# A limit on how many indirect scatters the GpSimd queue keeps in flight, for token rows and for expert result rows

A Trainium2 kernel in raw Bass, reviewed for correctness before it was run.

## The reference

~~~python
import numpy as np
import jax
import jax.numpy as jnp
def _softmax(x, axis=-1):
    return jax.nn.softmax(x, axis=axis)
def _gelu(x):
    return jax.nn.gelu(x, approximate=True)
def _silu(x):
    return jax.nn.silu(x)
def _sigmoid(x):
    return jax.nn.sigmoid(x)
def _layernorm(x, axis=-1, eps=1e-05):
    m = jnp.mean(x, axis=axis, keepdims=True)
    v = jnp.var(x, axis=axis, keepdims=True)
    return (x - m) / jnp.sqrt(v + eps)
def _scatter_add(tgt, idx, src, axis=0):
    return tgt.at[idx].add(src)
def _segment_sum(src, seg, n):
    return jax.ops.segment_sum(src, seg, n)
kernel_name = 'mk_seq_postln_d1_jaxref_r8_3d1109'
def setup_inputs(seed: int=0):
    np.random.seed(seed)
    _w = jnp.asarray
    def _L0_attn_setup():
        import jax, jax.numpy as jnp
        import numpy as np
        NUM_HEADS = 16
        CHUNK = 64
        RMS_EPS = 1.1920928955078125e-07
        def _forward(x, w_in, w_out):
            B, S, D = x.shape
            H, hd, C = (NUM_HEADS, D // NUM_HEADS, CHUNK)
            proj = x @ w_in.T
            q, k, v, a, g = jnp.split(proj, 5, axis=-1)
            rs = lambda t: t.reshape(B, S, H, hd)
            q, k, v, a, g = map(rs, (q, k, v, a, g))
            q = q * jax.lax.rsqrt(jnp.mean(q * q, axis=-1, keepdims=True) + RMS_EPS)
            k = jnp.tanh(k)
            a = jnp.clip(jax.nn.sigmoid(a + 2.0), 0.6, 0.9995)
            u = k * v
            NC = S // C
            a_r = a.reshape(B, NC, C, H, hd).transpose(1, 0, 2, 3, 4)
            u_r = u.reshape(B, NC, C, H, hd).transpose(1, 0, 2, 3, 4)
            def step(state, au):
                a_c, u_c = au
                prefix = jnp.cumprod(a_c, axis=1)
                acc = jnp.cumsum(u_c / jnp.maximum(prefix, 1e-06), axis=1)
                states = prefix * (state[:, None] + acc)
                return (states[:, -1], states)
            state0 = jnp.zeros((B, H, hd), dtype=jnp.float32)
            _, mem = jax.lax.scan(step, state0, (a_r, u_r))
            memory = mem.transpose(1, 0, 2, 3, 4).reshape(B, S, H, hd)
            gate = jax.nn.sigmoid(g)
            y = gate * (q * memory) + (1.0 - gate) * v
            return y.reshape(B, S, D) @ w_out.T
        key = jax.random.key(seed)
        k1, k2, k3 = jax.random.split(key, 3)
        B, S, D = (2, 512, 256)
        x = jax.random.normal(k1, (B, S, D), dtype=jnp.float32)
        w_in = jax.random.normal(k2, (5 * D, D), dtype=jnp.float32) * 0.02
        w_out = jax.random.normal(k3, (D, D), dtype=jnp.float32) * 0.02
        return {'x': x, 'w_in': w_in, 'w_out': w_out}
    _L0_attn_in = _L0_attn_setup()
    def _L0_ffn_setup():
        import jax, jax.numpy as jnp
        import numpy as np
        B, S, H = (2, 64, 256)
        E, I, K = (64, 176, 6)
        NS = 2
        SH_I = I * NS
        key = jax.random.key(seed)
        ks = jax.random.split(key, 6)
        s = 0.02
        return {'hidden_states': jax.random.normal(ks[0], (B, S, H), jnp.float32), 'gate_w': jax.random.normal(ks[1], (E, H), jnp.float32) * s, 'experts_w1': jax.random.normal(ks[2], (E, I, H), jnp.float32) * s, 'experts_w2': jax.random.normal(ks[3], (E, H, I), jnp.float32) * s, 'shared_gate_up': jax.random.normal(ks[4], (2 * SH_I, H), jnp.float32) * s, 'shared_down': jax.random.normal(ks[5], (H, SH_I), jnp.float32) * s}
    _L0_ffn_in = _L0_ffn_setup()
    _d = {'L0_attn_x': _L0_attn_in['x'], 'L0_attn_w_in': _L0_attn_in['w_in'], 'L0_attn_w_out': _L0_attn_in['w_out'], 'L0_ffn_gate_w': _L0_ffn_in['gate_w'], 'L0_ffn_experts_w1': _L0_ffn_in['experts_w1'], 'L0_ffn_experts_w2': _L0_ffn_in['experts_w2'], 'L0_ffn_shared_gate_up': _L0_ffn_in['shared_gate_up'], 'L0_ffn_shared_down': _L0_ffn_in['shared_down']}
    _x0 = _d['L0_attn_x']
    _d['L0_attn_x'] = jax.random.normal(jax.random.fold_in(jax.random.key(seed), 1), (4, 256, 256), dtype=_x0.dtype)
    del _x0
    return _d
def reference(L0_attn_x, L0_attn_w_in, L0_attn_w_out, L0_ffn_gate_w, L0_ffn_experts_w1, L0_ffn_experts_w2, L0_ffn_shared_gate_up, L0_ffn_shared_down):
    def _L0_attn_ref(x, w_in, w_out):
        import jax, jax.numpy as jnp
        import numpy as np
        NUM_HEADS = 16
        CHUNK = 64
        RMS_EPS = 1.1920928955078125e-07
        def _forward(x, w_in, w_out):
            B, S, D = x.shape
            H, hd, C = (NUM_HEADS, D // NUM_HEADS, CHUNK)
            proj = x @ w_in.T
            q, k, v, a, g = jnp.split(proj, 5, axis=-1)
            rs = lambda t: t.reshape(B, S, H, hd)
            q, k, v, a, g = map(rs, (q, k, v, a, g))
            q = q * jax.lax.rsqrt(jnp.mean(q * q, axis=-1, keepdims=True) + RMS_EPS)
            k = jnp.tanh(k)
            a = jnp.clip(jax.nn.sigmoid(a + 2.0), 0.6, 0.9995)
            u = k * v
            NC = S // C
            a_r = a.reshape(B, NC, C, H, hd).transpose(1, 0, 2, 3, 4)
            u_r = u.reshape(B, NC, C, H, hd).transpose(1, 0, 2, 3, 4)
            def step(state, au):
                a_c, u_c = au
                prefix = jnp.cumprod(a_c, axis=1)
                acc = jnp.cumsum(u_c / jnp.maximum(prefix, 1e-06), axis=1)
                states = prefix * (state[:, None] + acc)
                return (states[:, -1], states)
            state0 = jnp.zeros((B, H, hd), dtype=jnp.float32)
            _, mem = jax.lax.scan(step, state0, (a_r, u_r))
            memory = mem.transpose(1, 0, 2, 3, 4).reshape(B, S, H, hd)
            gate = jax.nn.sigmoid(g)
            y = gate * (q * memory) + (1.0 - gate) * v
            return y.reshape(B, S, D) @ w_out.T
        return _forward(x, w_in, w_out)
    def _L0_ffn_ref(hidden_states, gate_w, experts_w1, experts_w2, shared_gate_up, shared_down):
        import jax, jax.numpy as jnp
        import numpy as np
        B, S, H = (2, 64, 256)
        E, I, K = (64, 176, 6)
        NS = 2
        SH_I = I * NS
        orig_shape = hidden_states.shape
        x = hidden_states.reshape(-1, orig_shape[-1])
        router_logits = x @ gate_w.T
        probs = jax.nn.softmax(router_logits, axis=-1)
        topk_w, topk_idx = jax.lax.top_k(probs, K)
        topk_w = topk_w / jnp.sum(topk_w, axis=-1, keepdims=True)
        combine = jnp.sum(jax.nn.one_hot(topk_idx, E, dtype=x.dtype) * topk_w[..., None], axis=1)
        h = jax.nn.silu(jnp.einsum('th,eih->tei', x, experts_w1))
        y = jnp.einsum('tei,ehi->teh', h, experts_w2)
        routed_out = jnp.einsum('teh,te->th', y, combine)
        gu = x @ shared_gate_up.T
        g, u = jnp.split(gu, 2, axis=-1)
        shared_out = jax.nn.silu(g) * u @ shared_down.T
        return (routed_out + shared_out).reshape(orig_shape)
    x = L0_attn_x
    x = _layernorm(x + _L0_attn_ref(x, L0_attn_w_in, L0_attn_w_out), axis=-1)
    x = _layernorm(x + _L0_ffn_ref(x, L0_ffn_gate_w, L0_ffn_experts_w1, L0_ffn_experts_w2, L0_ffn_shared_gate_up, L0_ffn_shared_down), axis=-1)
    return x
_drawn_inputs = setup_inputs
def setup_inputs(seed=0):
    import zlib
    import numpy as np
    out = dict(_drawn_inputs(seed))
    spreads = {}
    factors = {'L0_ffn_gate_w': 3.082,
     'L0_ffn_experts_w1': 2.815,
     'L0_ffn_experts_w2': 2.81,
     'L0_ffn_shared_gate_up': 2.845,
     'L0_ffn_shared_down': 2.843}
    for name, (base, spread) in spreads.items():
        noise = np.random.default_rng([zlib.crc32(name.encode()), seed]).standard_normal(out[name].shape)
        drawn = base * np.exp(spread * noise) if base else spread * noise
        out[name] = jnp.asarray(drawn.astype(out[name].dtype))
    for name, factor in factors.items():
        out[name] = (out[name] * factor).astype(out[name].dtype)
    return out
~~~

## The kernel before

This version passed the check below.

Parts that the change does not touch are left out, as marked.

~~~python
from contextlib import ExitStack
import concourse.bass as bass
from concourse import mybir
P = 128
F32 = mybir.dt.float32
BF16 = mybir.dt.bfloat16
U32 = mybir.dt.uint32
I32 = mybir.dt.int32
ALU = mybir.AluOpType
ACT = mybir.ActivationFunctionType
AX_X = mybir.AxisListType.X
B, S, D = 4, 256, 256
T = B * S
TT = T // P
TB = S // P
DC = D // P
HEADS, HD, CHUNK = 16, 16, 64
E, I, K = 64, 176, 6
IH = I // 2
SI = 2 * I
SM = [128, 128, 96]
UNITS = [(n, b * S, (b + 1) * S) for b in range(B) for n in range(3)]
RMS_EPS, LN_EPS = 1.1920928955078125e-07, 1e-5
W = DC * S
LANE = 2 * HEADS
PMIN, PMAX = 1e-6, 1e6
XC, XV, XI, XS, XW = D, D + E, D + E + 8, D + E + 14, D + E + 16
TOP = 2 * E * P
MISS = 8192.0
CHOSEN = 1024.0
BIG = 3.0e38
U = 8
UP = U // 2
WP = 12
GROUPS = [1, 1] + [2] * 13 + [1] * 4
IA, IB = P, I - P
ODD = 64
HP = 2 * P + P
G = 4
ONE, ALL = 16, 16 * TT
NEAR = [1, 2, 4, 6]
NEAR_END = 10
FIELD = 4
EARLY = 2
C_ID, C_TRI, C_ONE = 0, 128, 256
C_BASE = 384
C_OWN = C_BASE + E
C_IDS = C_OWN + E
C_HS = C_IDS + TT * 8
C_HX = C_HS + DC * LANE
C_TWO, C_EPS, C_RMS = C_HX + 2 * P, C_HX + 2 * P + 1, C_HX + 2 * P + 2
C_NEAR = C_HX + 2 * P + 4
C_FIELD = C_NEAR + 4
C_END = C_FIELD + 4
KQ, KK, KV, KA, KG = 0, 1, 2, 3, 4
BK, BV, BA, BG = 1, 2, 3, 4
QIN = (0, 6, 7, 4)
QOUT = (0, 0, 6, 4)
def build(nc, x_tok, x_t, w_in, w_out, gate, w1, w2, gu, down, const, out):
    rows_dram = nc.dram_tensor("slot_rows", [E * P, XW], F32).ap()
    part_dram = nc.dram_tensor("part_rows", [T * K, D], F32).ap()
    with ExitStack() as ctx:
        def sb(name, shape, dt=F32):
            return ctx.enter_context(nc.sbuf_tensor(name, shape, dt))
        def sem(name):
            return ctx.enter_context(nc.semaphore(name))
        bank = [ctx.enter_context(nc.psum_tensor(f"bank{i}", [P, 512], F32)) for i in range(8)]
# ... lines 68 to 114 left out
        TD = TT * D
# ... lines 116 to 134 left out
        far_n = sb("far_n", [16, 1], I32)
        near_c = sb("near_c", [16, len(NEAR)])
        near_s = sb("near_s", [16, 1])
        near_n = sb("near_n", [16, 1], I32)
# ... lines 139 to 141 left out
        ident = cst[:, C_ID:C_ID + P]
        x_loaded = [sem(f"x_loaded{b}") for b in range(B)]
        k_loaded = [sem(f"k_loaded{i}") for i in range(5)]
        loaded = [sem(f"loaded{i}") for i in range(8)]
        LX, LWOUT, LGATE, LGU, LDN, LCST, LDN2, LX0 = range(8)
        warm = sem("warm")
        zero_ready = sem("zero_ready")
        rows_zeroed = sem("rows_zeroed")
        tri_ready = sem("tri_ready")
        q_ready = sem("q_ready")
        q_squared = sem("q_squared")
        q_copied = sem("q_copied")
        sumsq_ready = sem("sumsq_ready")
        msq_ready = sem("msq_ready")
        rsq_ready = sem("rsq_ready")
        qscale_ready = sem("qscale_ready")
        qn_ready = sem("qn_ready")
        a_made = sem("a_made")
        k_made = sem("k_made")
        v_made = sem("v_made")
        g_made = sem("g_made")
        a_kept = sem("a_kept")
        k_kept = sem("k_kept")
        v_kept = sem("v_kept")
        g_kept = sem("g_kept")
        kv_ready = sem("kv_ready")
        gated_q_ready = sem("gated_q_ready")
        gated_v_ready = sem("gated_v_ready")
        y_ready = sem("y_ready")
        attn_ready = sem("attn_ready")
        attn_used = sem("attn_used")
        var_ready = sem("var_ready")
        rstd_ready = sem("rstd_ready")
        x1_ready = sem("x1_ready")
        x1t_ready = sem("x1t_ready")
        x1t_copied = sem("x1t_copied")
        logit_ready = sem("logit_ready")
        ntop_ready = sem("ntop_ready")
        exp_ready = sem("exp_ready")
        mask_ready = sem("mask_ready")
        rank_ready = sem("rank_ready")
        rank_used = sem("rank_used")
        slot_ready = sem("slot_ready")
        scattered = [sem(f"scattered{k}") for k in range(6)]
        sh_gu_ready = sem("sh_gu_ready")
        sh_silu_ready = sem("sh_silu_ready")
        sh_h_ready = sem("sh_h_ready")
        sh_y_ready = sem("sh_y_ready")
        sh_y_used = sem("sh_y_used")
        cnt_ready = sem("cnt_ready")
        meta_ready = sem("meta_ready")
        ends_ready = sem("ends_ready")
        ends_turned = sem("ends_turned")
        far_known = sem("far_known")
        near_known = sem("near_known")
        put_issued = sem("put_issued")
        landed = sem("landed")
        w_ready = [sem(f"w_ready{u}") for u in range(WP)]
        xg_ready = [sem(f"xg_ready{u}") for u in range(UP)]
        put = [sem(f"put{u}") for u in range(U)]
        found_ready = sem("found_ready")
        xt_ready = sem("xt_ready")
        xt_copied = sem("xt_copied")
        h_ready = sem("h_ready")
        silu_ready = sem("silu_ready")
        ymm_ready = sem("ymm_ready")
        y_copied = sem("y_copied")
        routed_done = sem("routed_done")
        over_zero = sem("over_zero")
        over_zidx = sem("over_zidx")
        over_loaded = sem("over_loaded")
        over_h = sem("over_h")
        over_silu = sem("over_silu")
        over_ymm = sem("over_ymm")
        over_added = sem("over_added")
        over_step = sem("over_step")
        sp_turn = sem("sp_turn")
        parts_loaded = [sem(f"parts_loaded{i}") for i in range(7)]
        parts_used = sem("parts_used")
        fvar_ready = sem("fvar_ready")
        fstd_ready = sem("fstd_ready")
        scale_ready = sem("scale_ready")
        fin_ready = sem("fin_ready")
        fin_last = sem("fin_last")
        out_stored = sem("out_stored")
        dstep = sem("dstep")
        block = ctx.enter_context(nc.Block())
        @block.sync
        def _(sp):
            for kind in (KA, KK, KQ, KV, KG):
                sp.dma_start(win[:, kind], w_in[kind].rearrange("p (c n) -> p c n", c=DC)).then_inc(k_loaded[kind], 16)
                if kind == KK:
                    sp.dma_start(cst[:], const).then_inc(loaded[LCST], 16)
            tokens = x_tok.rearrange("(t p) d -> p t d", p=P)
            sp.dma_start(wout[:], w_out.rearrange("(c p) n -> p c n", p=P)).then_inc(loaded[LWOUT], 16)
            sp.dma_start(xtok[:, 0:TB], tokens[:, 0:TB]).then_inc(loaded[LX0], 16)
            sp.dma_start(gatew[:], gate.rearrange("(c p) n -> p c n", p=P)).then_inc(loaded[LGATE], 16)
            sp.wait_ge(zero_ready, 1)
            sp.dma_start(rows_dram.rearrange("(p n u) w -> p n (u w)", p=P, u=U),
                         xg[:].rearrange("p u w -> p (u w)")[:, None, :].broadcast_to([P, E // U, U * XW])
                         ).then_inc(rows_zeroed, 16)
            sp.dma_start(xtok[:, TB:TT], tokens[:, TB:TT]).then_inc(loaded[LX], 16)
            sp.dma_start(guw[:], gu.rearrange("(c p) n -> p c n", p=P)).then_inc(loaded[LGU], 16)
            sp.dma_start(downw[:, 0:2, :], down[0:2 * P].rearrange("(c p) n -> p c n", p=P)).then_inc(loaded[LDN], 16)
            sp.dma_start(downw[0:SM[2], 2, :], down[2 * P:SI]).then_inc(loaded[LDN2], 16)
            def load_weights(j):
                sp.dma_start(w1r[j % WP], w1[j * P:(j + 1) * P, :]).then_inc(w_ready[j % WP], 16)
                sp.dma_start(w2r[j % WP], w2[j * P:(j + 1) * P, :]).then_inc(w_ready[j % WP], 16)
            def load_rows(j):
                u = 2 * j % U
                sp.dma_start(xg[:, u:u + 2, :], rows_dram[2 * j * P:2 * (j + 1) * P, :].rearrange("(n p) w -> p n w", p=P)
                             ).then_inc(xg_ready[j % UP], 16)
            for j in range(WP - 2):
                if j == WP - 4:
                    for made in (a_made, k_made, v_made, g_made):
                        sp.wait_ge(made, B)
                load_weights(j)
            need = {}
            def load_need(k):
                lowest = sum(1 << FIELD * g for g in range(len(NEAR)))
                word = sp.value_load(near_n[8 + k:9 + k, 0:1], min_val=lowest, max_val=lowest * (ALL // ONE))
                for g in range(len(NEAR)):
                    field = word << FIELD if g == 0 else word >> FIELD * (g - 1)
                    need[k, g] = sp.to_reg(field & (15 * ONE))
            def wait_slots(j):
                if j == 0:
                    sp.wait_ge(near_known, 1)
                    load_need(2)
                    load_need(3)
                    for k in range(2):
                        sp.wait_ge(scattered[k], ALL)
                if j == 2:
                    load_need(4)
                    load_need(5)
                if j in NEAR:
                    for k in range(2, min(2 * j + 2, K)):
                        sp.wait_ge(scattered[k], need[k, NEAR.index(j)])
                if j == NEAR_END:
                    for k in range(2, K):
                        sp.wait_ge(scattered[k], ALL)
            for j in range(UP):
                wait_slots(j)
                load_rows(j)
            for j in range(UP, E // 2):
                sp.wait_ge(xt_ready, j - UP + 1)
                sp.wait_ge(found_ready, (2 * (j - UP) + 1) // G + 1)
                wait_slots(j)
                load_rows(j)
                if WP - 2 <= j + 2 < E // 2:
                    if j + 2 < WP:
                        sp.wait_ge(sh_y_used, TT)
                    else:
                        sp.wait_ge(ymm_ready, j + 2 - WP + 1)
                    load_weights(j + 2)
            sp.wait_ge(meta_ready, 1)
            over = sp.value_load(meta[0:1, 0:1], min_val=0, max_val=1)
            with sp.If(over > 0):
                sp.wait_ge(ymm_ready, E // 2)
                with sp.Fori(0, E // 2) as n:
                    sp.dma_start(w1r[0], w1[bass.ds(n * P, P), :]).then_inc(over_loaded, 16)
                    sp.dma_start(w2r[0], w2[bass.ds(n * P, P), :]).then_inc(over_loaded, 16)
                    sp.wait_ge(over_ymm, 2 * TT * n + 2 * TT)
                    sp.sem_inc(sp_turn, 1)
                sp.wait_ge(routed_done, 1)
            rows = part_dram.rearrange("(k p t) d -> k p (t d)", k=K, p=P)
            sp.wait_ge(far_known, 1)
            sp.wait_ge(ymm_ready, E // 2 - WP + 4)
            for k in range(K):
                if k < EARLY:
                    sp.wait_ge(landed, sp.value_load(far_n[k:k + 1, 0:1], min_val=1, max_val=E))
                else:
                    for e in range(E - K + k - (U - 1 if k == EARLY else 0), E - K + k + 1):
                        sp.wait_ge(put[e % U], 16 * (e // U + 1))
                if k == K - 1:
                    sp.wait_ge(parts_used, 1)
                for h in range(2 if k == K - 1 else 1):
                    n = TD // 2 if k == K - 1 else TD
                    sp.dma_start(parts[k][:, h * n:(h + 1) * n], rows[k][:, h * n:(h + 1) * n]
                                 ).then_inc(parts_loaded[k + h], 16)
            for t in range(TT):
                if t < TT - 1:
                    sp.wait_ge(fin_ready, t + 1)
                else:
                    sp.wait_ge(fin_last, 1)
                sp.dma_start(out[t * P:(t + 1) * P, :], base[:, t, :]).then_inc(out_stored, 16)
            sp.wait_ge(out_stored, 16 * TT)
        @block.gpsimd
        def _(pool):
            nc.gpsimd.memset(xg[:], 0.0).then_inc(zero_ready, 1)
            last_slot = pool.to_reg(E * P - 1)
            last_row = pool.to_reg(T * K - 1)
            def gates(b):
                i = b % 2
                pool.wait_ge(k_kept, b + 1)
                pool.wait_ge(v_kept, b + 1)
                nc.gpsimd.tensor_tensor(kk[i], kk[i], vv[i], ALU.mult).then_inc(kv_ready, 1)
                pool.wait_ge(g_kept, 2 * b + 2)
                nc.gpsimd.tensor_tensor(og[i], og[i], vv[i], ALU.mult).then_inc(gated_v_ready, 1)
                pool.wait_ge(qn_ready, 1 if b == 0 else B)
                nc.gpsimd.tensor_tensor(gg[i], gg[i], qn[b], ALU.mult).then_inc(gated_q_ready, 1)
            def spread(t, k):
                n = t * K + k
                nc.gpsimd.indirect_dma_start(rows_dram, bass.IndirectOffsetOnAxis(ap=slot[:, n:n + 1], axis=0),
                                             x1[:, t, :], None, bounds_check=last_slot, oob_is_err=False
                                             ).then_inc(scattered[k], 16)
            gates(0)
            gates(1)
            pool.wait_ge(rows_zeroed, 16)
            LOW = 4
            pool.wait_ge(slot_ready, 1)
            for k in range(K):
                spread(0, k)
            for k in range(LOW):
                spread(1, k)
            pool.wait_ge(slot_ready, 2)
            for k in range(LOW):
                spread(2, k)
                spread(3, k)
            for t in (1, 2):
                for k in range(LOW, K):
                    spread(t, k)
            pool.wait_ge(slot_ready, 3)
            for k in range(LOW):
                spread(4, k)
                spread(5, k)
            spread(3, LOW)
            pool.wait_ge(slot_ready, B)
            for k in range(LOW):
                spread(6, k)
                spread(7, k)
            for t in range(4, TT):
                spread(t, LOW)
            for t in range(3, TT):
                spread(t, LOW + 1)
            def put_rows(e):
                pool.wait_ge(found_ready, e // G + 1)
                pool.wait_ge(y_copied, e + 1)
                nc.gpsimd.indirect_dma_start(part_dram, bass.IndirectOffsetOnAxis(ap=rid[:, e:e + 1], axis=0),
                                             ysb[:, e % U, :], None, bounds_check=last_row, oob_is_err=False
                                             ).then_inc(put[e % U], 16)
            for e in range(E):
                put_rows(e)
            pool.sem_inc(put_issued, 1)
            for u in range(U):
                pool.wait_ge(put[u], 16 * (E // U))
            pool.wait_ge(meta_ready, 1)
            over = pool.value_load(meta[0:1, 0:1], min_val=0, max_val=1)
            with pool.If(over > 0):
                pool.wait_ge(over_zidx, 5)
                nc.gpsimd.memset(ysb[:, 0, :], 0.0).then_inc(over_zero, 1)
                pool.wait_ge(over_zero, 1)
                for n in range(TT * K):
                    nc.gpsimd.indirect_dma_start(part_dram, bass.IndirectOffsetOnAxis(ap=over_z[:, n:n + 1], axis=0),
                                                 ysb[:, 0, :], None, bounds_check=T * K - 1, oob_is_err=False
                                                 ).then_inc(over_step, 16)
                pool.wait_ge(over_step, 16 * TT * K)
                pool.wait_ge(over_added, E * (TT + 1))
            pool.sem_inc(routed_done, 1)
        @block.scalar
        def _(act):
            for b in range(B):
                act.dma_start(xT[:, b], x_t[b].rearrange("p (c t) -> p c t", c=DC)).then_inc(x_loaded[b], 16)
            act.wait_ge(warm, 2)
            nc.scalar.activation(fstd[:, 0:1], fstd[:, 1:2], ACT.Sigmoid)
            def square_q(b):
                act.wait_ge(q_copied, b + 1)
                nc.scalar.activation(sq[b], qn[b], ACT.Square).then_inc(q_squared, 1)
            def root_q(r, n):
                act.wait_ge(loaded[LCST], 16)
                act.wait_ge(sumsq_ready, n)
                nc.scalar.activation(msq[r, :], bank[5][r, 0:S], ACT.Sqrt, bias=cst[r, C_RMS:C_RMS + 1]).then_inc(msq_ready, 1)
            def keep_a(b):
                if b >= 2:
                    act.wait_ge(y_ready, b - 1)
                act.wait_ge(a_made, b + 1)
                nc.scalar.activation(av[b % 2][:], bank[BA][:], ACT.Sigmoid, bias=two[:]).then_inc(a_kept, 1)
            def free_kvg(b):
                if b == 1:
                    act.wait_ge(sumsq_ready, B)
                if b >= 2:
                    act.wait_ge(y_ready, b - 1)
            def keep_k(b):
                free_kvg(b)
                act.wait_ge(k_made, b + 1)
                nc.scalar.activation(kk[b % 2][:], bank[BK][:], ACT.Tanh).then_inc(k_kept, 1)
            def keep_v(b):
                free_kvg(b)
                act.wait_ge(v_made, b + 1)
                nc.scalar.activation(vv[b % 2][:], bank[BV][:], ACT.Copy).then_inc(v_kept, 1)
            def keep_g(b):
                free_kvg(b)
                act.wait_ge(g_made, b + 1)
                nc.scalar.activation(gg[b % 2][:], bank[BG][:], ACT.Sigmoid).then_inc(g_kept, 1)
                nc.scalar.activation(og[b % 2][:], bank[BG][:], ACT.Sigmoid, scale=-1.0).then_inc(g_kept, 1)
            def root(b):
                act.wait_ge(var_ready, b + 1)
                if b > 0:
                    act.wait_ge(x1_ready, b)
                nc.scalar.activation(rstd[:], mv[:, :, 1], ACT.Sqrt, bias=cst[:, C_EPS:C_EPS + 1]).then_inc(rstd_ready, 1)
            def keep_x1t(b):
                act.wait_ge(x1t_ready, b + 1)
                nc.scalar.activation(x1T[:, :, b * S:(b + 1) * S],
                                     bank[6][:].rearrange("p (c t) -> p c t", c=DC), ACT.Copy).then_inc(x1t_copied, 1)
            def power(b):
                act.wait_ge(ntop_ready, b + 1)
                for i in range(TB):
                    t = b * TB + i
                    nc.scalar.activation(x1[:, t, XC:XC + E], bank[5][:, i * E:(i + 1) * E], ACT.Exp, bias=ntop[:, i:i + 1])
                    ins = nc.scalar.activation(ex[:, i, :], top[:, i, 0:K], ACT.Exp, bias=ntop[:, i:i + 1],
                                               accum_out=x1[:, t, XS:XS + 1])
                ins.then_inc(exp_ready, 1)
            def shared_gate(n):
                m = SM[n % 3]
                act.wait_ge(sh_gu_ready, 2 * n + 1)
                if n >= 2:
                    act.wait_ge(sh_h_ready, n - 1)
                w = UNITS[n][2] - UNITS[n][1]
                nc.scalar.activation(sg[n % 2][0:m, 0:w], bank[1 + n % 2][0:m, 0:w], ACT.Silu).then_inc(sh_silu_ready, 1)
            keep_a(0)
            keep_k(0)
            square_q(0)
            keep_v(0)
            keep_g(0)
            root_q(slice(0, LANE), 1)
            square_q(1)
            square_q(2)
            square_q(3)
            root_q(slice(0, P), B)
            keep_a(1)
            root(0)
            keep_v(1)
            keep_k(1)
            keep_x1t(0)
            keep_g(1)
            keep_a(2)
            power(0)
            keep_v(2)
            keep_g(2)
            keep_k(2)
            root(1)
            keep_x1t(1)
            keep_v(3)
            power(1)
            keep_k(3)
            keep_a(3)
            keep_g(3)
            root(2)
            shared_gate(0)
            keep_x1t(2)
            shared_gate(1)
            shared_gate(2)
            power(2)
            shared_gate(3)
            shared_gate(4)
            root(3)
            shared_gate(5)
            shared_gate(6)
            keep_x1t(3)
            shared_gate(7)
            power(3)
            shared_gate(8)
            shared_gate(9)
            shared_gate(10)
            shared_gate(11)
            def silu(j):
                act.wait_ge(h_ready, j + 1)
                if j >= UP:
                    act.wait_ge(ymm_ready, j - UP + 1)
                nc.scalar.activation(hT[:, j % UP, 0:HP], bank[2 + j % 2][:, 0:HP], ACT.Silu).then_inc(silu_ready, 1)
            def weigh_y(e):
                act.wait_ge(found_ready, e // G + 1)
                if e >= U:
                    act.wait_ge(put[e % U], 16 * (e // U))
                    act.sem_inc(landed, 1)
                act.wait_ge(ymm_ready, e // 2 + 1)
                nc.scalar.activation(ysb[:, e % U, :], bank[4 + e % 4][:, 0:D], ACT.Copy,
                                     scale=wts[:, e:e + 1]).then_inc(y_copied, 1)
            firsts = [sum(GROUPS[:g]) for g in range(len(GROUPS) + 1)]
            for s in range(1, len(GROUPS) + 2):
                if s <= len(GROUPS):
                    for j in range(firsts[s - 1], firsts[s]):
                        silu(j)
                if s >= 2:
                    for e in range(2 * firsts[s - 2], 2 * firsts[s - 1]):
                        weigh_y(e)
            for u in range(U):
                act.wait_ge(put[u], 16 * (E // U))
                act.sem_inc(landed, 1)
            act.wait_ge(meta_ready, 1)
            over = act.value_load(meta[0:1, 0:1], min_val=0, max_val=1)
            with act.If(over > 0):
                with act.Fori(0, E // 2) as n:
                    for i in range(2):
                        for t in range(TT):
                            act.wait_ge(over_h, 2 * TT * n + i * TT + t + 1)
                            nc.scalar.activation(hT[:, 0, 0:HP], bank[2][:, 0:HP], ACT.Silu).then_inc(over_silu, 1)
            def root_f(g):
                act.wait_ge(fvar_ready, g + 1)
                nc.scalar.activation(fstd[:, g * TB:(g + 1) * TB], fmv[:, g * TB:(g + 1) * TB, 1], ACT.Sqrt,
                                     bias=cst[:, C_EPS:C_EPS + 1]).then_inc(fstd_ready, 1)
            def scale_f(t):
                act.wait_ge(scale_ready, t // TB + 1)
                nc.scalar.activation(base[:, t, :], base[:, t, :], ACT.Identity, bias=fshift[:, t:t + 1],
                                     scale=fstd[:, t:t + 1]).then_inc(fin_ready, 1)
            for g in range(TT // TB):
                root_f(g)
                if g > 0:
                    scale_f(TB * g - 2)
                    scale_f(TB * g - 1)
            scale_f(TT - 2)
        @block.tensor
        def _(pe):
            mm, tp = nc.tensor.matmul, nc.tensor.transpose
            def project(out, kind, b):
                for c2 in range(DC):
                    for c in range(DC):
                        last = mm(out[:, c2 * S:(c2 + 1) * S], win[:, kind, c, c2 * P:(c2 + 1) * P],
                                  xT[:, b, c, :], start=(c == 0), stop=(c == DC - 1))
                return last
            def sum_squares(b):
                pe.wait_ge(q_squared, b + 1)
                for c in range(DC):
                    last = mm(bank[5][b * LANE:(b + 1) * LANE, 0:S],
                              cst[:, C_HS + c * LANE:C_HS + (c + 1) * LANE],
                              sq[b][:, c * S:(c + 1) * S], start=(c == 0), stop=(c == DC - 1))
                last.then_inc(sumsq_ready, 1)
            def spread_scale(b):
                r = slice(b * LANE, (b + 1) * LANE)
                for c in range(DC):
                    last = mm(bank[QOUT[b]][:, c * S:(c + 1) * S], cst[r, C_HX + c * P:C_HX + (c + 1) * P],
                              rsq[r, :], start=True, stop=True)
                last.then_inc(qscale_ready, 1)
            def kind(b, bk, k, kept, made):
                if b == 0:
                    pe.wait_ge(k_loaded[k], 16)
                else:
                    pe.wait_ge(kept, 2 * b if kept is g_kept else b)
                project(bank[bk], k, b).then_inc(made, 1)
            A_KIND, K_KIND = (BA, KA, a_kept, a_made), (BK, KK, k_kept, k_made)
            V_KIND, G_KIND = (BV, KV, v_kept, v_made), (BG, KG, g_kept, g_made)
# ... lines 582 to 765 left out
            def up_first(j):
# ... lines 767 to 769 left out
                if j == 0:
                    pe.wait_ge(meta_ready, 1)
                    pe.wait_ge(sh_h_ready, len(UNITS))
                pe.wait_ge(xt_copied, j + 1)
                for i in range(2):
# ... lines 775 to 790 left out
            def down_rest(j):
# ... lines 792 to 795 left out
                last.then_inc(ymm_ready, 1)
            firsts = [sum(GROUPS[:g]) for g in range(len(GROUPS) + 1)]
            pairs = [range(firsts[g], firsts[g + 1]) for g in range(len(GROUPS))]
            for s in range(len(GROUPS) + 2):
                if s < len(GROUPS) and s != 1:
                    for j in pairs[s]:
                        turn_x(j)
                if 1 <= s <= len(GROUPS):
                    for j in pairs[s - 1]:
                        up_first(j)
                if s >= 2:
# ... lines 807 to 810 left out
                    for j in pairs[s - 2]:
                        down_first(j)
                if 1 <= s <= len(GROUPS):
                    for j in pairs[s - 1]:
                        up_rest(j)
# ... lines 816 to 843 left out
        def _(dve):
# ... lines 845 to 947 left out
            def count_ends():
                dve.wait_ge(ends_turned, 1)
                link(v.tensor_reduce(end[:], bank[0][0:16, 0:P], AX_X, ALU.max))
                link(v.scalar_tensor_tensor(near_c[:], cst[0:16, C_NEAR:C_NEAR + len(NEAR)], end[:],
                                            cst[0:16, C_FIELD:C_FIELD + len(NEAR)], ALU.is_le, ALU.mult))
                link(v.tensor_reduce(near_s[:], near_c[:], AX_X, ALU.add))
                v.tensor_scalar(near_n[:], near_s[:], float(sum(1 << FIELD * g for g in range(len(NEAR)))), None,
                                ALU.add).then_inc(near_known, 1)
                link(v.tensor_scalar(far_c[:], end[:], 1.0 / P, TOP / P + 0.505, ALU.mult, ALU.add))
# ... lines 957 to 1116 left out
def constants():
# ... lines 1118 to 1129 left out
    last = np.array(NEAR[1:] + [NEAR_END]) * 2
    c[:, C_NEAR:C_NEAR + len(NEAR)] = TOP - P * last + 1
    c[:, C_FIELD:C_FIELD + len(NEAR)] = [(ALL // ONE - 1) << FIELD * g for g in range(len(NEAR))]
    c[:, C_EPS] = LN_EPS
    c[:, C_RMS] = RMS_EPS
# ... lines 1135 to 1141 left out
def kernel(**inputs):
# ... lines 1143 to 1168 left out
    aps = [nc.dram_tensor(k, a.shape, F32, kind="ExternalInput").ap() for k, a in arrays.items()]
    out = nc.dram_tensor("out", [T, D], F32, kind="ExternalOutput").ap()
# ... lines 1171 to 1174 left out
~~~

## The change

The GpSimd engine issues 48 indirect scatters of token rows into `slot_rows` and 64 indirect scatters of expert results into `part_rows`. The change bounds how many are outstanding, so that the software descriptor ring never holds more than a few scatters' worth of descriptors. Before each token scatter the engine waits for the one issued three earlier, using the per-rank `scattered` semaphores and a running count. Before each result scatter it waits for the one issued four earlier, using the per-slot `put` semaphores.

~~~diff
--- before.py
+++ after.py
@@ -338,10 +338,16 @@
                 pool.wait_ge(g_kept, 2 * b + 2)
                 nc.gpsimd.tensor_tensor(og[i], og[i], vv[i], ALU.mult).then_inc(gated_v_ready, 1)
                 pool.wait_ge(qn_ready, 1 if b == 0 else B)
                 nc.gpsimd.tensor_tensor(gg[i], gg[i], qn[b], ALU.mult).then_inc(gated_q_ready, 1)
+            SPREADS, PUTS = 3, 4
+            sent = []
             def spread(t, k):
                 n = t * K + k
+                if len(sent) >= SPREADS:
+                    ahead = sent[-SPREADS]
+                    pool.wait_ge(scattered[ahead], 16 * sent[:len(sent) - SPREADS + 1].count(ahead))
+                sent.append(k)
                 nc.gpsimd.indirect_dma_start(rows_dram, bass.IndirectOffsetOnAxis(ap=slot[:, n:n + 1], axis=0),
                                              x1[:, t, :], None, bounds_check=last_slot, oob_is_err=False
                                              ).then_inc(scattered[k], 16)
             gates(0)
@@ -375,8 +381,10 @@
                 spread(t, LOW + 1)
             def put_rows(e):
                 pool.wait_ge(found_ready, e // G + 1)
                 pool.wait_ge(y_copied, e + 1)
+                if e >= PUTS:
+                    pool.wait_ge(put[(e - PUTS) % U], 16 * ((e - PUTS) // U + 1))
                 nc.gpsimd.indirect_dma_start(part_dram, bass.IndirectOffsetOnAxis(ap=rid[:, e:e + 1], axis=0),
                                              ysb[:, e % U, :], None, bounds_check=last_row, oob_is_err=False
                                              ).then_inc(put[e % U], 16)
             for e in range(E):
~~~

## The check

The check is the build for the chip, then a run in the instruction-level simulator with its race detector on. The run must end, and the outputs must be finite and agree with the reference within bounds. The ways it can end:

A. it passes
B. a data race: two accesses to the same memory (SBUF, PSUM or DRAM) that nothing orders, a PSUM bank conflict among them
C. a semaphore race: a wait that different increments can meet, or an increment or clear that is not ordered with a wait and can change what the wait sees
D. deadlock or hang: instructions wait on each other for ever, whether the build finds the cycle, the simulator stops, or the run times out
E. NaN or inf turns up in an output or on the way
F. wrong values: finite, but they differ from the reference by more than the check allows
G. a read of memory that was never written or still holds another tile's data, or an access out of bounds
H. the build refuses the kernel: no space, an operand or instruction that the hardware rules do not allow, or a check of the builder such as low-precision accumulation
I. the chip stops the program with an error

## The review, before the run

The change adds only waits on the GpSimd stream. No address, shape, dtype or arithmetic changes, so wrong values, NaN, out-of-bounds access and build refusal could only come indirectly.

**Indexing of `sent`.** With n entries, `sent[-SPREADS]` is entry n-3, and `sent[:len(sent) - SPREADS + 1]` covers entries 0 to n-3. The count therefore includes the awaited scatter and nothing later. The target is always at most 16 times the scatters of that rank already issued, so it can always be reached. Spot checks:
- n=3 waits `scattered[0] >= 16`.
- n=13 waits for (2,0), the third of rank 0, so 48.
- n=47 waits for (4,5), the fifth of rank 5, so 80.

**Totals.** The program still issues 8 scatters for each of 6 ranks, so each `scattered[k]` ends at 128 = `ALL`. The SP waits on `ALL` are unchanged.

**Deadlock in the spreads.** Each new wait is on a DMA already issued from the same queue, which needs nothing further from GpSimd. `slot_ready` comes from work that takes no input from the scatters in the code shown. Safe.

**Puts.** `put_rows(e)` waits `put[(e - PUTS) % U] >= 16 * ((e - PUTS) // U + 1)`. For e=4 that is `put[0] >= 16`; for e=12 it is `put[0] >= 32`. Scatter e-4 has been issued, and the next user of that slot is e+4, which comes later in program order. The previous user, e-12, was already awaited by ScalarE through `put[e % U]` in `weigh_y(e-4)`. Exactly one increment can meet each of these waits.

**Cycle through ScalarE.** `weigh_y(e)` needs put e-8 and `put_rows(e)` needs put e-4. Both lie in the past, so there is no cycle. `landed`, `put_issued` and the tail waits are unchanged.

**Data ordering.** `x1`, `slot`, `ysb` and `rid` keep their former producers and waits. SP readers of `rows_dram` still wait on `scattered` at the old counts. The extra waits only add order.

**Least trusted place: the partial waits on `scattered`.** Scatters of one rank are often adjacent. At n=13 the entries in flight are (2,0), (3,0) and (2,1). The wait is `scattered[0] >= 48` from a value of 32, and both (2,0) and (3,0) post to that semaphore. In the runs `spread(t, LOW)` for t=4..7 and `spread(t, LOW + 1)` for t=3..7, three scatters on one semaphore are outstanding.

On the chip a DMA semaphore counts 16 separate engine completions. The Trainium skill, "DMA: Bandwidth & Descriptors", warns that two DMAs in flight on one semaphore can meet an intermediate count early. The wait is thus only an approximate throttle. No data access relies on it, so an early pass loosens the bound and corrupts nothing.

The question is whether the detector objects to the form of the wait. The version before already had that form. `need[k, g]` is 16 or 128, because each field of `near_n` is 1 or 8. A rank whose lowest expert lies beyond the window gives `sp.wait_ge(scattered[k], 16)`.

Ranks are ordered by expert index, so rank 3 within experts 0–3 is rare: about 0.02 expected tokens out of 1024. The 16 case therefore ran, on a semaphore that eight scatters of the same queue increment with nothing but queue order between them, and it passed.

That suggests increments from this one queue are taken as ordered. One difference remains: the old wait probably found its value already reached, while the new ones block with several candidates in flight. The kernel elsewhere gives concurrent loads separate semaphores (`LDN`/`LDN2`, `parts_loaded[k + h]`), which keeps the doubt alive.

Chances: A 54%, B 2%, C 39%, D 2%, E 0.5%, F 1%, G 0.5%, H 0.5%, I 0.5%.

Forecast: A

## The result

The version failed with a semaphore race.

~~~text
SemaphoreRace: Pool (I-505) waits for semaphore $155 scattered0 >= 48, which can be met by Pool (I-499) (incremented it to 48) and also by Pool (I-501) (incremented it to 64): on hardware the wait may pass after either.
~~~

## The repair

A later version passed the same check. Against the failing version:

~~~diff
--- before.py
+++ after.py
@@ -333,25 +333,24 @@
             def gates(b):
                 i = b % 2
                 pool.wait_ge(k_kept, b + 1)
                 pool.wait_ge(v_kept, b + 1)
                 nc.gpsimd.tensor_tensor(kk[i], kk[i], vv[i], ALU.mult).then_inc(kv_ready, 1)
                 pool.wait_ge(g_kept, 2 * b + 2)
                 nc.gpsimd.tensor_tensor(og[i], og[i], vv[i], ALU.mult).then_inc(gated_v_ready, 1)
                 pool.wait_ge(qn_ready, 1 if b == 0 else B)
                 nc.gpsimd.tensor_tensor(gg[i], gg[i], qn[b], ALU.mult).then_inc(gated_q_ready, 1)
-            SPREADS, PUTS = 3, 4
+            AHEAD, PUTS = 3, 4
             sent = []
             def spread(t, k):
                 n = t * K + k
-                if len(sent) >= SPREADS:
-                    ahead = sent[-SPREADS]
-                    pool.wait_ge(scattered[ahead], 16 * sent[:len(sent) - SPREADS + 1].count(ahead))
+                if len(sent) >= AHEAD and sent[-AHEAD] not in sent[1 - AHEAD:]:
+                    pool.wait_ge(scattered[sent[-AHEAD]], 16 * sent.count(sent[-AHEAD]))
                 sent.append(k)
                 nc.gpsimd.indirect_dma_start(rows_dram, bass.IndirectOffsetOnAxis(ap=slot[:, n:n + 1], axis=0),
                                              x1[:, t, :], None, bounds_check=last_slot, oob_is_err=False
                                              ).then_inc(scattered[k], 16)
             gates(0)
             gates(1)
             pool.wait_ge(rows_zeroed, 16)
             LOW = 4
             pool.wait_ge(slot_ready, 1)
~~~

## Why

The fault is the wait that the change put into `spread`:

`pool.wait_ge(scattered[ahead], 16 * sent[:len(sent) - SPREADS + 1].count(ahead))`

It waits for the scatter issued three earlier, but the semaphore belongs to a rank. Other scatters of that rank may already be in flight behind the awaited one.

Number the scatters from 0 in issue order.
- 0–5 are `spread(0, k)` for k = 0 to 5.
- 6–9 are `spread(1, k)` for k = 0 to 3.
- The next loop, `spread(2, k)` then `spread(3, k)`, gives 10 = (2,0), 11 = (3,0), 12 = (2,1), 13 = (3,1).

Before scatter 13, `sent[-3]` is scatter 10, of rank 0. Rank 0 has been issued as scatters 0, 6 and 10, so the wait is `scattered0 >= 48`. Scatter 11, the fourth of rank 0, is already issued and carries the value to 64.

These are the message's numbers: the increment to 48 is (2,0) and the increment to 64 is (3,0). No other GpSimd wait on `scattered0` in the scatters asks for 48. No wait before scatters 3 to 12 has a later scatter of the awaited rank already issued, so this is the first ambiguous one.

By the same count, 19 of the 45 new waits are ambiguous. The tool printed one.

The cure is the guard in the repair, `sent[-AHEAD] not in sent[1 - AHEAD:]`. It drops the wait when either of the two later scatters has the same rank. The waits that remain ask for everything issued so far on that semaphore. Before scatter 14, for example, scatter 11 is awaited, the later two are rank 1, and the wait is `scattered0 >= 64`. Only completion of all four rank-0 scatters gives that, and the next rank-0 scatter is number 22, later on the same queue.

`sent.count(sent[-AHEAD])` equals the old slice count whenever the guard lets the wait through, so it is a simplification. The rename of `SPREADS` to `AHEAD` is cosmetic. The `PUTS` waits are unchanged in the version that passed, so they are not the fault. There, scatter e is issued only after e-4 is awaited, and the slot is next used by e+4.

The guard removes the ambiguity itself. It also gives up part of the limit: no wait stands before scatters 42, 43 and 44, so 39 to 44, six scatters, can be outstanding. One way to keep a strict limit of three is a semaphore that is never shared by scatters in flight together, for example one per place in a rotation; another is to wait, where the guard now drops the wait, for the full count issued on that rank (neither was run).

The evidence does not settle why the checker accepted SP's `sp.wait_ge(scattered[k], need[k, NEAR.index(j)])`, whose register can hold 16. Whether 16 occurred in a run, whether the increments had landed by then, or whether register-valued waits are judged differently is not shown.

## On a chip

The wait can pass early on a chip: the Trainium skill, "DMA: Bandwidth & Descriptors", says two DMAs in flight on one semaphore can fill a count before the first has fully landed. In the code shown, no reader of `slot_rows` relies on this wait, so the effect would be a looser limit on outstanding scatters rather than wrong data. Whether a looser limit could overfill the descriptor ring is not shown.

## The review in hindsight

The review found the fault and chose another letter. It named the site, the value and both increments: at n=13, "`scattered[0] >= 48` from a value of 32, and both (2,0) and (3,0) post to that semaphore." It also cited the chip rule that makes this ambiguous.

The wrong step was "That suggests increments from this one queue are taken as ordered." It rested on "The 16 case therefore ran", which is a deduction from an expected token count; no printed run shows the value in `near_n`. Even if 16 did occur, that wait sits on SP, takes its value from a register, and comes after SP has waited for all of ranks 0 and 1. It is a poor precedent for an immediate wait on GpSimd with two scatters of that rank issued and not yet waited for.

The review noticed this difference ("the new ones block with several candidates in flight") and still gave the precedent more weight than the cited rule. Its remark that an early pass corrupts nothing was right as far as the code shows, and it kept that apart from the question of what the detector accepts.

The code held the contrast. The `put` waits have one candidate each, as the review showed, while the `scattered` wait at n=13 has two.

The analysis of deadlock and of the put chain was sound, and the unchanged put lines passed in the repaired version.

## What to carry to other kernels

When a wait is added on a semaphore that several DMAs share, list the increments already issued at that point, and those that another engine can issue before the wait passes. If any comes after the awaited one on the same semaphore and was issued without first waiting for the awaited one, an intermediate count that the waiting engine does not already know to be reached is ambiguous, even when all come from one queue and no data depends on the wait. Wait for the full count that can have been issued by then, or give DMAs in flight together separate semaphores. An existing wait that passed is a weak precedent where its engine, its kind of value or the increments in flight differ.
